# Two-layer patch transformer with windowed causal attention, FP8 MLP, int8 projection

A Trainium2 kernel in raw Bass, and a series of changes to it. Each change is traced through the code, then its result is given.

The kernel embeds 1,024 patch tokens as eight 128-token tiles, handled as two halves of four tiles, and then runs attention, an FP8 MLP, a second attention and an int8-quantised projection. The tensor engine fills four `abank` banks that the scalar engine empties and two `dslot` slots that the vector engine empties; `act_full`/`act_emptied` and `dve_full`/`dve_emptied` count every use. The vector engine computes layer statistics, normalisation and all of softmax but the exponential, and orders its own dependent instructions with `settle`, which waits until `dve_step` has reached the number of steps issued so far. Pool raises the variance to the power -0.5 and adds the output bias, while SP loads the weights and stores `y` two tiles at a time. `ot` and `y` are views into `patches`, whose contents are no longer needed after the embedding.

## The inputs

The reference program's inputs, by name, type and shape:

~~~text
x: float32 [64, 3, 64, 64]
L0_tok_W: float32 [256, 768]
L0_tok_b: float32 [256]
L0_tok_pos_emb: float32 [16, 256]
L0_attn_Q_w: float32 [16, 256, 64]
L0_attn_Q_b: float32 [16, 64]
L0_attn_K_w: float32 [16, 256, 64]
L0_attn_K_b: float32 [16, 64]
L0_attn_V_w: float32 [16, 256, 64]
L0_attn_V_b: float32 [16, 64]
L0_attn_O_w: float32 [16, 64, 256]
L0_attn_O_b: float32 [256]
L0_ffn_w1: float32 [1024, 256]
L0_ffn_b1: float32 [1024]
L0_ffn_w2: float32 [256, 1024]
L0_ffn_b2: float32 [256]
L1_attn_W_qkv: float32 [256, 3072]
L1_attn_b_qkv: float32 [3072]
L1_attn_W_out: float32 [1024, 256]
L1_attn_b_out: float32 [256]
L1_ffn_rhs: float32 [256, 256]
~~~

## The kernel

This version passes the check below.

~~~python
from contextlib import ExitStack
import numpy as np
import concourse.bass as bass
from concourse import mybir
ALU = mybir.AluOpType
ACT = mybir.ActivationFunctionType
AX = mybir.AxisListType
F32 = mybir.dt.float32
BF16 = mybir.dt.bfloat16
FP16 = mybir.dt.float16
FP8 = mybir.dt.float8e4
P = 128
IMAGES, PATCHES, D, HEADS, DH = 64, 16, 256, 16, 64
TOKENS = IMAGES * PATCHES
TILES = TOKENS // P
HALVES = 2
HT = TILES // HALVES
HALF = HT * P
KD = D // P
FEAT = 3 * 16 * 16
KF = FEAT // P
PAIRS = HEADS // 2
QUADS = HEADS // 4
HDIM = HEADS * DH
FFN = 4 * D
KH = FFN // P
WIN = 32
GROUPS = P // WIN
UNIT = 4 * HT
EPS = 1e-5
NEG_MASK = -100000.0
FAR = -3.0e38
INT8_MAX = 127.0
MAGIC = 1.5 * 2.0 ** 23
A_SETUP = 4
A_FIRST = HT
QK_AT = [0, 8, 14, 20]
V_AT = [4, 24]
T_AT = 28
AV_AT = [12, 18, 32, 34]
A_ATTN = 36
A_FFN = KH + HT
A_BASE = [A_SETUP + A_FIRST]
for uses in (A_ATTN, A_FFN, A_ATTN):
    A_BASE.append(A_BASE[-1] + HALVES * uses)
D_ATTN = PAIRS + HT // 2
D_OUT = HT // 2
D_BASE = [HALVES * D_OUT]
for uses in (D_ATTN, D_OUT, D_ATTN):
    D_BASE.append(D_BASE[-1] + HALVES * uses)
A_RING, D_RING = 4, 2
def build(nc, t):
    with ExitStack() as ctx:
        def sb(name, shape, dt=F32):
            return ctx.enter_context(nc.sbuf_tensor(name, shape, dt))
        def sem(name):
            return ctx.enter_context(nc.semaphore(name))
        patches = sb("patches", [P, KF, TOKENS])
        tok_w = sb("tok_w", [P, KF, D])
        tok_bias = sb("tok_bias", [P, D])
        pos = sb("pos", [P, D])
        wqkv = [sb(f"wqkv{l}", [P, KD, 3 * HDIM]) for l in range(2)]
        wo = [sb(f"wo{l}", [P, PAIRS, D]) for l in range(2)]
        bqkv = [sb(f"bqkv{l}", [P, 3 * PAIRS]) for l in range(2)]
        bq8 = [sb(f"bq8_{l}", [P, PAIRS]) for l in range(2)]
        bo = [sb(f"bo{l}", [P, D]) for l in range(2)]
        w1 = sb("w1", [P, KD, FFN])
        b1 = sb("b1", [P, KH])
        w2 = sb("w2", [P, KH, D])
        w2q = sb("w2q", [P, KH, D], FP8)
        b2 = sb("b2", [P, D])
        b2q = sb("b2q", [P, D], FP16)
        keep = sb("keep", [P, WIN])
        masked = sb("masked", [P, WIN])
        alibi = sb("alibi", [P, HEADS, WIN])
        ident = sb("ident", [P, P])
        identb = sb("identb", [P, P], BF16)
        ones = sb("ones", [P, P])
        h = sb("h", [P, TILES, D])
        xn = sb("xn", [P, HT, D])
        xt = sb("xt", [P, KD, HALF])
        qt = sb("qt", [P, 2, 2, HALF])
        kt = sb("kt", [P, 2, 2, HALF])
        v = sb("v", [P, 2, HT, HDIM // 2])
        ot = patches[:, 0:PAIRS * HALF // TOKENS, :].rearrange("p k (a n) -> p (k a) n", n=HALF)
        S = sb("S", [P, 2, UNIT, WIN])
        pt = sb("pt", [P, 2, UNIT, P])
        rowmax = sb("rowmax", [P, UNIT])
        rowsum = sb("rowsum", [P, UNIT])
        rinv = sb("rinv", [P, UNIT])
        hq = sb("hq", [P, KH, HALF], FP8)
        o16 = sb("o16", [P, 2, D], FP16)
        stats = sb("stats", [P, HT, 6])
        halves = sb("halves", [P, 4, HT])
        idle = sb("idle", [P, 1])
        mean = sb("mean", [P, TILES])
        veps = sb("veps", [P, HT])
        mhalf = sb("mhalf", [P, HT])
        rstd = sb("rstd", [P, TILES])
        rT = sb("rT", [P, KD, D])
        rmax = sb("rmax", [P, KD])
        rscale = sb("rscale", [P, KD])
        rrec = sb("rrec", [P, KD])
        rqT = sb("rqT", [P, KD, D], BF16)
        rdiag = sb("rdiag", [P, KD, P])
        rq = sb("rq", [P, KD, D], BF16)
        rsb = sb("rsb", [P, D])
        amax = sb("amax", [P, HT])
        tscale = sb("tscale", [P, HT])
        trec = sb("trec", [P, HT])
        xq = sb("xq", [P, HT, D], BF16)
        xqT = sb("xqT", [P, KD, HALF], BF16)
        scaled = sb("scaled", [P, 2, D])
        y = patches[:, KF - 2:KF, :].rearrange("p k (i d) -> p (k i) d", d=D)
        abank = [ctx.enter_context(nc.psum_tensor(f"abank{i}", [P, 512], F32)) for i in range(A_RING)]
        dslot = [ctx.enter_context(nc.psum_tensor(f"dslot{i}", [P, 2, 512], F32)) for i in range(D_RING)]
        act_full = sem("act_full")
        act_emptied = sem("act_emptied")
        dve_full = sem("dve_full")
        dve_emptied = sem("dve_emptied")
        dve_step = sem("dve_step")
        shifted = sem("shifted")
        exped = sem("exped")
        pt_ready = sem("pt_ready")
        xn_ready = sem("xn_ready")
        xq_ready = sem("xq_ready")
        var_ready = sem("var_ready")
        rstd_ready = sem("rstd_ready")
        h_biased = sem("h_biased")
        y_ready = sem("y_ready")
        y_out = sem("y_out")
        pool_step = sem("pool_step")
        consts = sem("consts")
        setup = sem("setup")
        rq_ready = sem("rq_ready")
        tokb_ready = sem("tokb_ready")
        loaded = {}
        loads = [
            ("rT", rT[:, :, :], t["rT"]), ("tok_w", tok_w[:, :, :], t["tok_w"]),
            ("patches0", patches[:, :, 0:HALF], t["patches"][:, :, 0:HALF]),
            ("tok_bias", tok_bias[:, :], t["tok_bias"]), ("pos", pos[:, :], t["pos"]),
            ("patches1", patches[:, :, HALF:TOKENS], t["patches"][:, :, HALF:TOKENS]),
            ("bqkv0", bqkv[0][:, :], t["bqkv0"]), ("wqkv0", wqkv[0][:, :, :], t["wqkv0"]),
            ("keep", keep[:, :], t["keep"]), ("masked", masked[:, :], t["masked"]),
            ("bo0", bo[0][:, :], t["bo0"]), ("wo0", wo[0][:, :, :], t["wo0"]),
            ("w2", w2[:, :, :], t["w2"]), ("b2", b2[:, :], t["b2"]),
            ("w1", w1[:, :, :], t["w1"]), ("b1", b1[:, :], t["b1"]),
            ("bqkv1", bqkv[1][:, :], t["bqkv1"]), ("wqkv1", wqkv[1][:, :, :], t["wqkv1"]),
            ("alibi", alibi[:, :, :], t["alibi"]),
            ("bo1", bo[1][:, :], t["bo1"]), ("wo1", wo[1][:, :, :], t["wo1"]),
        ]
        for name, _, _ in loads:
            loaded[name] = sem("ld_" + name)
        block = ctx.enter_context(nc.Block())
        @block.sync
        def _(sp):
            for name, dst, src in loads:
                sp.dma_start(dst, src).then_inc(loaded[name], 16)
            out = t["out"].rearrange("(t p) d -> p t d", p=P)
            for i in range(TILES // 2):
                sp.wait_ge(y_ready, 2 * i + 2)
                sp.dma_start(out[:, 2 * i:2 * i + 2, :], y[:, 2 * i:2 * i + 2, :]).then_inc(y_out, 16)
            sp.wait_ge(y_out, 16 * (TILES // 2))
        @block.gpsimd
        def _(pool):
            pool.memset(ident[:, :], 0.0).then_inc(pool_step, 1)
            pool.wait_ge(pool_step, 1)
            pool.affine_select(out=ident[:, :], in_=ident[:, :], compare_op=ALU.not_equal, fill=1.0, base=0,
                               pattern=[[-1, P]], channel_multiplier=1).then_inc(pool_step, 1)
            pool.wait_ge(pool_step, 2)
            pool.tensor_copy(identb[:, :], ident[:, :]).then_inc(consts, 1)
            pool.memset(ones[:, :], 1.0).then_inc(consts, 1)
            pool.memset(mhalf[:, :], -0.5).then_inc(consts, 1)
            pool.memset(pt[:, 0, :, :], 0.0).then_inc(consts, 1)
            pool.memset(pt[:, 1, :, :], 0.0).then_inc(consts, 1)
            pool.wait_ge(loaded["tok_bias"], 16)
            pool.wait_ge(loaded["pos"], 16)
            pool.tensor_tensor(tok_bias[:, :], tok_bias[:, :], pos[:, :], ALU.add).then_inc(tokb_ready, 1)
            pool.wait_ge(consts, 3)
            def power(k, half):
                pool.wait_ge(var_ready, k + 1)
                pool.tensor_tensor(rstd[:, bass.ds(half * HT, HT)], veps[:, :], mhalf[:, :], ALU.pow)\
                    .then_inc(rstd_ready, 1)
            def attention(layer, stage):
                pool.wait_ge(loaded[f"bo{layer}"], 16)
                with pool.Fori(0, HALVES) as half:
                    pool.wait_ge(xn_ready, half + (2 * stage + 1))
                    for i in range(HT):
                        at = h[:, bass.ds(half * HT + i, 1), :]
                        last = pool.tensor_tensor(at, at, bo[layer][:, :].rearrange("p (a d) -> p a d", a=1),
                                                  ALU.add)
                    last.then_inc(h_biased, 1)
                    power(half + (2 * stage + 2), half)
            for half in range(HALVES):
                power(half, half)
            attention(0, 0)
            for half in range(HALVES):
                power(half + 4, half)
            attention(1, 2)
        @block.tensor
        def _(pe):
            def a_use(n, at):
                if not (isinstance(n, int) and n < A_RING):
                    pe.wait_ge(act_emptied, n + (1 - A_RING))
                return abank[at % A_RING]
            def d_use(n, at):
                if not (isinstance(n, int) and n < D_RING):
                    pe.wait_ge(dve_emptied, n + (1 - D_RING))
                return dslot[at % D_RING]
            def transposes(n, at):
                for i in range(HT):
                    bank = a_use(n + i, at + i)
                    for k in range(KD):
                        mm = pe.transpose(bank[:, k * P:(k + 1) * P], xn[:, i, k * P:(k + 1) * P], ident[:, :])
                    mm.then_inc(act_full, 1)
            pe.wait_ge(consts, 2)
            pe.wait_ge(rq_ready, 2)
            for k in range(KD):
                bank = a_use(k, k)[:, 0:D // 2].bitcast(BF16)
                for c in range(KD):
                    mm = pe.transpose(bank[:, c * P:(c + 1) * P], rqT[:, c, k * P:(k + 1) * P], identb[:, :])
                mm.then_inc(act_full, 1)
            for c in range(KD):
                pe.matmul(a_use(KD + c, KD + c)[:, 0:P], ones[:, :], rdiag[:, c, :], start=True, stop=True)\
                    .then_inc(act_full, 1)
            pe.wait_ge(loaded["tok_w"], 16)
            for half in range(HALVES):
                pe.wait_ge(loaded[f"patches{half}"], 16)
                for s in range(D_OUT):
                    slot = d_use(half * D_OUT + s, s)
                    for e in range(2):
                        i = half * HT + 2 * s + e
                        for k in range(KF):
                            mm = pe.matmul(slot[:, e, 0:D], patches[:, k, i * P:(i + 1) * P], tok_w[:, k, :],
                                           start=(k == 0), stop=(k == KF - 1))
                    mm.then_inc(dve_full, 1)
            pe.wait_ge(xn_ready, 1)
            transposes(A_SETUP, A_SETUP)
            def attention(layer, stage):
                pe.wait_ge(loaded[f"wqkv{layer}"], 16)
                pe.wait_ge(loaded[f"wo{layer}"], 16)
                w, wout = wqkv[layer], wo[layer]
                with pe.Fori(0, HALVES) as half:
                    a0 = half * A_ATTN + A_BASE[stage]
                    d0 = half * D_ATTN + D_BASE[stage]
                    def project_qk(q):
                        at = QK_AT[q]
                        for j in range(2):
                            for which in range(2):
                                bank = a_use(a0 + at, at)
                                col = which * HDIM + (2 * q + j) * P
                                for k in range(KD):
                                    mm = pe.matmul(bank[:, :], w[:, k, col:col + P], xt[:, k, :],
                                                   start=(k == 0), stop=(k == KD - 1))
                                mm.then_inc(act_full, 1)
                                at += 1
                    def project_v(c):
                        for i in range(HT):
                            at = V_AT[c] + i
                            bank = a_use(a0 + at, at)
                            col = 2 * HDIM + c * (HDIM // 2)
                            for k in range(KD):
                                mm = pe.matmul(bank[:, :], xt[:, k, i * P:(i + 1) * P],
                                               w[:, k, col:col + HDIM // 2], start=(k == 0), stop=(k == KD - 1))
                            mm.then_inc(act_full, 1)
                    def scores(q):
                        pe.wait_ge(act_emptied, a0 + (QK_AT[q] + 4))
                        for j in range(2):
                            slot = d_use(d0 + (2 * q + j), j)
                            for e in range(2):
                                lo = e * DH
                                for i in range(HT):
                                    cols = slice(i * P, (i + 1) * P)
                                    mm = pe.matmul(slot[:, e, cols], qt[lo:lo + DH, q % 2, j, cols],
                                                   kt[lo:lo + DH, q % 2, j, cols], start=True, stop=True)
                            mm.then_inc(dve_full, 1)
                    def attend(q):
                        pe.wait_ge(act_emptied, a0 + (V_AT[q // 2] + HT))
                        pe.wait_ge(pt_ready, half * QUADS + ((stage // 2) * HALVES * QUADS + q + 1))
                        for j in range(2):
                            at = AV_AT[q] + j
                            bank = a_use(a0 + at, at)
                            for e in range(2):
                                head = (4 * q + 2 * j + e) % (HEADS // 2)
                                for i in range(HT):
                                    mm = pe.matmul(bank[e * DH:(e + 1) * DH, i * P:(i + 1) * P],
                                                   v[:, q // 2, i, head * DH:(head + 1) * DH],
                                                   pt[:, q % 2, (2 * j + e) * HT + i, :], start=True, stop=True)
                            mm.then_inc(act_full, 1)
                    pe.wait_ge(act_emptied, a0)
                    project_qk(0)
                    project_v(0)
                    scores(0)
                    for q in range(1, QUADS):
                        project_qk(q)
                        scores(q)
                        if q < QUADS - 1:
                            attend(q - 1)
                    project_v(1)
                    pe.wait_ge(xn_ready, half + (2 * stage + 2))
                    transposes(a0 + T_AT, T_AT)
                    attend(2)
                    attend(3)
                    pe.wait_ge(act_emptied, a0 + A_ATTN)
                    for s in range(D_OUT):
                        slot = d_use(d0 + (PAIRS + s), s)
                        for e in range(2):
                            i = 2 * s + e
                            for k in range(PAIRS):
                                mm = pe.matmul(slot[:, e, 0:D], ot[:, k, i * P:(i + 1) * P], wout[:, k, :],
                                               start=(k == 0), stop=(k == PAIRS - 1))
                        mm.then_inc(dve_full, 1)
            def mlp(stage):
                pe.wait_ge(loaded["w1"], 16)
                for half in range(HALVES):
                    a0 = half * A_FFN + A_BASE[stage]
                    d0 = half * D_OUT + D_BASE[stage]
                    pe.wait_ge(act_emptied, a0)
                    for f in range(KH):
                        bank = a_use(a0 + f, f)
                        for k in range(KD):
                            mm = pe.matmul(bank[:, :], w1[:, k, f * P:(f + 1) * P], xt[:, k, :],
                                           start=(k == 0), stop=(k == KD - 1))
                        mm.then_inc(act_full, 1)
                    pe.wait_ge(xn_ready, half + (2 * stage + 2))
                    transposes(a0 + KH, KH)
                    pe.wait_ge(act_emptied, a0 + KH)
                    for s in range(D_OUT):
                        slot = d_use(d0 + s, s)
                        pe.wait_ge(setup, 1)
                        for e in range(2):
                            i = 2 * s + e
                            for f in range(KH):
                                mm = pe.matmul(slot[:, e, 0:D], hq[:, f, i * P:(i + 1) * P], w2q[:, f, :],
                                               start=(f == 0), stop=(f == KH - 1))
                        mm.then_inc(dve_full, 1)
            attention(0, 0)
            mlp(1)
            attention(1, 2)
            for half in range(HALVES):
                a0 = A_BASE[3] + half * HT
                pe.wait_ge(xq_ready, half + 1)
                for i in range(HT):
                    bank = a_use(a0 + i, i)[:, 0:D // 2].bitcast(BF16)
                    for k in range(KD):
                        mm = pe.transpose(bank[:, k * P:(k + 1) * P], xq[:, i, k * P:(k + 1) * P], identb[:, :])
                    mm.then_inc(act_full, 1)
                for s in range(D_OUT):
                    slot = d_use(D_BASE[3] + half * D_OUT + s, s)
                    pe.wait_ge(act_emptied, a0 + 2 * s + 2)
                    for e in range(2):
                        i = 2 * s + e
                        for k in range(KD):
                            mm = pe.matmul(slot[:, e, 0:D], xqT[:, k, i * P:(i + 1) * P], rq[:, k, :],
                                           start=(k == 0), stop=(k == KD - 1))
                    mm.then_inc(dve_full, 1)
        @block.scalar
        def _(act):
            def empty(n, at, dst, func=ACT.Copy, cols=None, **kw):
                act.wait_ge(act_full, n + 1)
                src = abank[at % A_RING][:, :] if cols is None else cols(abank[at % A_RING])
                act.activation(dst, src, func, **kw).then_inc(act_emptied, 1)
            def empty_transposes(n, at):
                for i in range(HT):
                    empty(n + i, at + i, xt[:, :, i * P:(i + 1) * P],
                          cols=lambda bank: bank[:, 0:D].rearrange("p (k n) -> p k n", k=KD))
            for k in range(KD):
                empty(k, k, rq[:, k, :], cols=lambda bank: bank[:, 0:D // 2].bitcast(BF16))
            for c in range(KD):
                empty(KD + c, KD + c, rsb[:, c * P:(c + 1) * P], cols=lambda bank: bank[:, 0:P])
            empty_transposes(A_SETUP, A_SETUP)
            def attention(layer, stage):
                act.wait_ge(loaded[f"bqkv{layer}"], 16)
                act.wait_ge(setup, 2 + layer)
                with act.Fori(0, HALVES) as half:
                    a0 = half * A_ATTN + A_BASE[stage]
                    def empty_qk(q, j):
                        pair, at = 2 * q + j, QK_AT[q] + 2 * j
                        empty(a0 + at, at, qt[:, q % 2, j, :], ACT.Identity,
                              bias=bq8[layer][:, pair:pair + 1], scale=DH ** -0.5)
                        empty(a0 + (at + 1), at + 1, kt[:, q % 2, j, :], ACT.Identity,
                              bias=bqkv[layer][:, PAIRS + pair:PAIRS + pair + 1])
                    def empty_v(c):
                        for i in range(HT):
                            at = V_AT[c] + i
                            empty(a0 + at, at, v[:, c, i, :])
                    def exp(q):
                        act.wait_ge(shifted, half * QUADS + ((stage // 2) * HALVES * QUADS + q + 1))
                        act.activation(S[:, q % 2, :, :], S[:, q % 2, :, :], ACT.Exp).then_inc(exped, 1)
                    def empty_o(q):
                        for j in range(2):
                            pair, at = 2 * q + j, AV_AT[q] + j
                            empty(a0 + at, at, ot[:, pair, :], ACT.Identity,
                                  bias=bqkv[layer][:, 2 * PAIRS + pair:2 * PAIRS + pair + 1])
                    empty_qk(0, 0)
                    empty_qk(0, 1)
                    empty_v(0)
                    for q in range(1, QUADS):
                        empty_qk(q, 0)
                        exp(q - 1)
                        empty_qk(q, 1)
                        if q < QUADS - 1:
                            empty_o(q - 1)
                    empty_v(1)
                    exp(3)
                    empty_transposes(a0 + T_AT, T_AT)
                    empty_o(2)
                    empty_o(3)
            attention(0, 0)
            act.wait_ge(loaded["b1"], 16)
            for half in range(HALVES):
                a0 = half * A_FFN + A_BASE[1]
                for f in range(KH):
                    empty(a0 + f, f, hq[:, f, :], ACT.Relu, bias=b1[:, f:f + 1], saturate=False)
                empty_transposes(a0 + KH, KH)
            attention(1, 2)
            for half in range(HALVES):
                a0 = A_BASE[3] + half * HT
                for i in range(HT):
                    empty(a0 + i, i, xqT[:, :, i * P:(i + 1) * P],
                          cols=lambda bank: bank[:, 0:D // 2].bitcast(BF16).rearrange("p (k n) -> p k n", k=KD))
        @block.vector
        def _(dve):
            done = [0, 0]
            def step(ins):
                done[1] += 1
                ins.then_inc(dve_step, 1)
            def settle(off=0):
                dve.wait_ge(dve_step, off + (done[0] + done[1]))
            dve.wait_ge(loaded["rT"], 16)
            step(dve.tensor_reduce(rmax[:, :], rT[:, :, :], AX.X, ALU.max, apply_absolute_value=True))
            settle()
            step(dve.tensor_scalar(rscale[:, :], rmax[:, :], 1e-12, 1.0 / INT8_MAX, ALU.max, ALU.mult))
            settle()
            step(dve.reciprocal(rrec[:, :], rscale[:, :]))
            settle()
            for c in range(KD):
                step(dve.tensor_scalar(rT[:, c, :], rT[:, c, :], rrec[:, c:c + 1], MAGIC, ALU.mult, ALU.add))
            settle()
            step(dve.tensor_scalar(rT[:, :, :], rT[:, :, :], MAGIC + INT8_MAX, MAGIC - INT8_MAX,
                                   ALU.min, ALU.max))
            settle()
            dve.tensor_scalar(rqT[:, :, :], rT[:, :, :], MAGIC, None, ALU.subtract).then_inc(rq_ready, 1)
            dve.wait_ge(consts, 1)
            for c in range(KD):
                last = dve.tensor_scalar(rdiag[:, c, :], ident[:, :], rscale[:, c:c + 1], None, ALU.mult)
            last.then_inc(rq_ready, 1)
            def hold():
                dve.memset(idle[:, :], 0.0)
            def statistics(half):
                settle(off_of[0])
                hold()
                for i in range(HT):
                    step(dve.bn_stats(stats[:, i, :], h[:, bass.ds(half * HT + i, 1), :]))
                settle(off_of[0])
                m_even, m_odd, q_even, q_odd = (stats[:, :, c] for c in (1, 4, 2, 5))
                total, diff, square, spread = (halves[:, c, :] for c in range(4))
                step(dve.tensor_tensor(total, m_even, m_odd, ALU.add))
                step(dve.tensor_tensor(diff, m_even, m_odd, ALU.subtract))
                step(dve.scalar_tensor_tensor(out=square, in0=q_even, scalar=D * EPS, in1=q_odd,
                                              op0=ALU.add, op1=ALU.add))
                settle(off_of[0])
                step(dve.tensor_scalar(mean[:, bass.ds(half * HT, HT)], total, 0.5, None, ALU.mult))
                step(dve.scalar_tensor_tensor(out=spread, in0=diff, scalar=0.25, in1=diff,
                                              op0=ALU.mult, op1=ALU.mult))
                settle(off_of[0])
                dve.scalar_tensor_tensor(out=veps[:, :], in0=square, scalar=1.0 / D, in1=spread,
                                         op0=ALU.mult, op1=ALU.add).then_inc(var_ready, 1)
            def normalise(k, half):
                settle(off_of[0])
                dve.wait_ge(rstd_ready, k + 1)
                hold()
                for i in range(HT):
                    last = dve.tensor_scalar(xn[:, i, :], h[:, bass.ds(half * HT + i, 1), :],
                                             mean[:, bass.ds(half * HT + i, 1)],
                                             rstd[:, bass.ds(half * HT + i, 1)], ALU.subtract, ALU.mult)
                last.then_inc(xn_ready, 1)
            off_of = [0]
            dve.wait_ge(tokb_ready, 1)
            for half in range(HALVES):
                for s in range(D_OUT):
                    dve.wait_ge(dve_full, half * D_OUT + s + 1)
                    for e in range(2):
                        ins = dve.tensor_tensor(h[:, half * HT + 2 * s + e, :], dslot[s][:, e, 0:D],
                                                tok_bias[:, :], ALU.add)
                        if e == 0:
                            step(ins)
                    ins.then_inc(dve_emptied, 1)
                dve.wait_ge(dve_emptied, (half + 1) * D_OUT)
                statistics(half)
                if half == 0:
                    normalise(0, 0)
            dve.wait_ge(loaded["w2"], 16)
            dve.tensor_copy(w2q[:, :, :], w2[:, :, :], saturate=False).then_inc(setup, 1)
            for layer in range(2):
                dve.wait_ge(loaded[f"bqkv{layer}"], 16)
                dve.tensor_scalar(bq8[layer][:, :], bqkv[layer][:, 0:PAIRS], DH ** -0.5, None, ALU.mult)\
                    .then_inc(setup, 1)
            dve.wait_ge(loaded["b2"], 16)
            dve.tensor_copy(b2q[:, :], b2[:, :]).then_inc(setup, 1)
            def attention(layer, stage, steps):
                done[0] += done[1]
                done[1] = 0
                if layer == 0:
                    dve.wait_ge(loaded["keep"], 16)
                    dve.wait_ge(loaded["masked"], 16)
                    dve.wait_ge(consts, 5)
                else:
                    dve.wait_ge(loaded["alibi"], 16)
                with dve.Fori(0, HALVES) as half:
                    a0 = half * A_ATTN + A_BASE[stage]
                    d0 = half * D_ATTN + D_BASE[stage]
                    off = half * steps
                    off_of[0] = off
                    def softmax_shift(q):
                        s = S[:, q % 2, :, :]
                        for j in range(2):
                            dve.wait_ge(dve_full, d0 + (2 * q + j + 1))
                            for g in range(GROUPS):
                                rows = slice(g * WIN, (g + 1) * WIN)
                                src = dslot[j][rows, :, :].rearrange("p e (i k) -> p e i k", k=P)[:, :, :, rows]
                                dst = S[rows, q % 2, j * 2 * HT:(j + 1) * 2 * HT, :]\
                                    .rearrange("p (e i) k -> p e i k", e=2)
                                if layer == 0:
                                    m = keep[rows, :].rearrange("p (e i k) -> p e i k", e=1, i=1)\
                                        .broadcast_to([WIN, 2, HT, WIN])
                                else:
                                    head = 4 * q + 2 * j
                                    m = alibi[rows, head:head + 2, :].rearrange("p e (i k) -> p e i k", i=1)\
                                        .broadcast_to([WIN, 2, HT, WIN])
                                ins = dve.tensor_tensor(dst, src, m, ALU.mult if layer == 0 else ALU.add)
                                if g < GROUPS - 1:
                                    step(ins)
                            ins.then_inc(dve_emptied, 1)
                        dve.wait_ge(dve_emptied, d0 + (2 * q + 2))
                        if layer == 0:
                            settle(off)
                            m = masked[:, :].rearrange("p (u k) -> p u k", u=1).broadcast_to([P, UNIT, WIN])
                            step(dve.tensor_tensor(s, s, m, ALU.add))
                        settle(off)
                        step(dve.tensor_reduce(rowmax[:, :], s, AX.X, ALU.max))
                        settle(off)
                        m = rowmax[:, :].rearrange("p (u k) -> p u k", k=1).broadcast_to([P, UNIT, WIN])
                        dve.tensor_tensor(s, s, m, ALU.subtract).then_inc(shifted, 1)
                    def softmax_finish(q):
                        unit = half * QUADS + ((stage // 2) * HALVES * QUADS + q + 1)
                        s = S[:, q % 2, :, :]
                        dve.wait_ge(exped, unit)
                        step(dve.tensor_reduce(rowsum[:, :], s, AX.X, ALU.add))
                        settle(off)
                        step(dve.reciprocal(rinv[:, :], rowsum[:, :]))
                        settle(off)
                        m = rinv[:, :].rearrange("p (u k) -> p u k", k=1).broadcast_to([P, UNIT, WIN])
                        step(dve.tensor_tensor(s, s, m, ALU.mult))
                        settle(off)
                        reader = AV_AT[q - 2] if q >= 2 else AV_AT[q + 2] - A_ATTN
                        dve.wait_ge(act_full, a0 + (reader + 2))
                        for g in range(GROUPS):
                            rows = slice(g * WIN, (g + 1) * WIN)
                            last = dve.transpose(pt[rows, q % 2, :, rows], S[rows, q % 2, :, :])
                        last.then_inc(pt_ready, 1)
                    for q in range(QUADS):
                        softmax_shift(q)
                        softmax_finish(q)
                        if q == 1:
                            normalise(half + (2 * stage + 1), 1 - half)
                    dve.wait_ge(h_biased, half + (layer * HALVES + 1))
                    for s in range(D_OUT):
                        dve.wait_ge(dve_full, d0 + (PAIRS + s + 1))
                        for e in range(2):
                            at = h[:, bass.ds(half * HT + 2 * s + e, 1), :]
                            ins = dve.tensor_tensor(at, dslot[s][:, e:e + 1, 0:D], at, ALU.add)
                            if e == 0:
                                step(ins)
                        ins.then_inc(dve_emptied, 1)
                    dve.wait_ge(dve_emptied, d0 + D_ATTN)
                    statistics(half)
                assert done[1] == steps, done
                done[1] *= HALVES
            attention(0, 0, QUADS * 11 + D_OUT + HT + 5)
            done[0] += done[1]
            done[1] = 0
            dve.wait_ge(setup, 4)
            off_of[0] = 0
            for half in range(HALVES):
                d0 = half * D_OUT + D_BASE[1]
                normalise(half + 3, 1 - half)
                for s in range(D_OUT):
                    dve.wait_ge(dve_full, d0 + (s + 1))
                    for e in range(2):
                        ins = dve.tensor_tensor(o16[:, e, :], dslot[s][:, e, 0:D], b2q[:, :], ALU.add)
                        step(ins) if e == 0 else ins.then_inc(dve_emptied, 1)
                    dve.wait_ge(dve_emptied, d0 + (s + 1))
                    settle(off_of[0])
                    for e in range(2):
                        at = h[:, bass.ds(half * HT + 2 * s + e, 1), :]
                        step(dve.tensor_tensor(at, at, o16[:, e:e + 1, :], ALU.add))
                    settle(off_of[0])
                statistics(half)
            attention(1, 2, QUADS * 10 + D_OUT + HT + 5)
            off_of[0] = 0
            for half in range(HALVES):
                if half == 1:
                    dve.wait_ge(act_full, A_BASE[3] + HT)
                    normalise(7, 1)
                dve.wait_ge(xn_ready, 7 + half)
                step(dve.tensor_reduce(amax[:, :], xn[:, :, :], AX.X, ALU.max, apply_absolute_value=True))
                settle()
                step(dve.tensor_scalar(tscale[:, :], amax[:, :], 1e-12, 1.0 / INT8_MAX, ALU.max, ALU.mult))
                settle()
                step(dve.reciprocal(trec[:, :], tscale[:, :]))
                settle()
                for i in range(HT):
                    step(dve.tensor_scalar(xn[:, i, :], xn[:, i, :], trec[:, i:i + 1], MAGIC,
                                           ALU.mult, ALU.add))
                settle()
                step(dve.tensor_scalar(xn[:, :, :], xn[:, :, :], MAGIC + INT8_MAX, MAGIC - INT8_MAX,
                                       ALU.min, ALU.max))
                settle()
                dve.tensor_scalar(xq[:, :, :], xn[:, :, :], MAGIC, None, ALU.subtract).then_inc(xq_ready, 1)
                if half == 0:
                    dve.wait_ge(act_emptied, A_SETUP)
                for s in range(D_OUT):
                    n = D_BASE[3] + half * D_OUT + s
                    dve.wait_ge(dve_full, n + 1)
                    for e in range(2):
                        ins = dve.scalar_tensor_tensor(out=scaled[:, e, :], in0=dslot[s][:, e, 0:D],
                                                       scalar=tscale[:, 2 * s + e:2 * s + e + 1],
                                                       in1=rsb[:, :], op0=ALU.mult, op1=ALU.mult)
                        step(ins) if e == 0 else ins.then_inc(dve_emptied, 1)
                    dve.wait_ge(dve_emptied, n + 1)
                    settle()
                    for e in range(2):
                        i = half * HT + 2 * s + e
                        ins = dve.tensor_tensor(y[:, i, :], scaled[:, e, :], h[:, i, :], ALU.add)
                        ins.then_inc(y_ready, 1)
                    if s == 0 or half == 0:
                        dve.wait_ge(y_ready, half * HT + 2 * s + 2)
def kernel(**inputs):
    import concourse.bacc as bacc
    from concourse.bass_utils import run_bass_kernel_spmd
    x = {k: np.asarray(a) for k, a in inputs.items()}
    def chunks(w):
        return w.reshape(-1, P, w.shape[1]).transpose(1, 0, 2)
    def rows(b):
        return np.broadcast_to(b.reshape(1, -1), (P, b.size))
    def columns(b):
        return b.reshape(-1, P).T
    img = x["x"].reshape(IMAGES, 3, 4, 16, 4, 16)
    arrays = {
        "patches": chunks(img.transpose(1, 3, 5, 0, 2, 4).reshape(FEAT, TOKENS)),
        "tok_w": chunks(x["L0_tok_W"].T),
        "tok_bias": rows(x["L0_tok_b"]),
        "pos": np.tile(x["L0_tok_pos_emb"], (P // PATCHES, 1)),
    }
    l0 = [x[f"L0_attn_{n}_w"].transpose(1, 0, 2).reshape(D, HDIM) for n in "QKV"]
    arrays["wqkv0"] = chunks(np.concatenate(l0, axis=1))
    arrays["bqkv0"] = columns(np.concatenate([x[f"L0_attn_{n}_b"].reshape(-1) for n in "QKV"]))
    arrays["wo0"] = chunks(x["L0_attn_O_w"].reshape(HDIM, D))
    arrays["bo0"] = rows(x["L0_attn_O_b"])
    l1 = x["L1_attn_W_qkv"].reshape(D, HEADS, 3, DH).transpose(0, 2, 1, 3).reshape(D, 3 * HDIM)
    arrays["wqkv1"] = chunks(l1)
    arrays["bqkv1"] = columns(x["L1_attn_b_qkv"].reshape(HEADS, 3, DH).transpose(1, 0, 2).reshape(-1))
    arrays["wo1"] = chunks(x["L1_attn_W_out"])
    arrays["bo1"] = rows(x["L1_attn_b_out"])
    arrays["w1"] = chunks(x["L0_ffn_w1"].T)
    arrays["b1"] = columns(x["L0_ffn_b1"])
    arrays["w2"] = chunks(x["L0_ffn_w2"].T)
    arrays["b2"] = rows(x["L0_ffn_b2"])
    arrays["rT"] = chunks(x["L1_ffn_rhs"].T)
    f32 = np.float32
    q, k = np.arange(P)[:, None] % WIN, np.arange(WIN)[None, :]
    same, causal = q // PATCHES == k // PATCHES, q >= k
    arrays["keep"] = (same & causal).astype(f32)
    arrays["masked"] = np.where(same, np.where(causal, f32(0), f32(NEG_MASK)), f32(FAR))
    slopes = f32(2) ** (-np.linspace(1.0, 8.0, HEADS, dtype=f32))
    distance = -np.abs(q - k).astype(f32)
    arrays["alibi"] = np.where((same & causal)[:, None, :], slopes[None, :, None] * distance[:, None, :], f32(FAR))
    arrays = {n: np.ascontiguousarray(a) for n, a in arrays.items()}
    nc = bacc.Bacc("TRN2", target_bir_lowering=False, num_devices=1)
    t = {n: nc.dram_tensor(n + "_dram", a.shape, mybir.dt.from_np(a.dtype), kind="ExternalInput").ap()
         for n, a in arrays.items()}
    t["out"] = nc.dram_tensor("out_dram", (TOKENS, D), F32, kind="ExternalOutput").ap()
    build(nc, t)
    r = run_bass_kernel_spmd(nc, [{n + "_dram": a for n, a in arrays.items()}], core_ids=[0])
    return r.results[0]["out_dram"].reshape(IMAGES, PATCHES, D)
~~~

## The check

Each version is built for the chip and then run in the instruction-level simulator with its race detector on. The run must end, and the outputs must be finite and agree with the reference within bounds. A version can fail by a data race (a PSUM bank conflict among them), a semaphore race, a deadlock, NaN or inf, wrong values, a read of memory that it has not written, or a refusal by the build. The simulator fills memory that was never written with NaN and refuses most reads of bytes that still belong to an earlier tile.

## Change 1, to the kernel above

~~~diff
--- before.py
+++ after.py
@@ -91,9 +91,7 @@
         hq = sb("hq", [P, KH, HALF], FP8)
         o16 = sb("o16", [P, 2, D], FP16)
         stats = sb("stats", [P, HT, 6])
-        halves = sb("halves", [P, 4, HT])
-        idle = sb("idle", [P, 1])
-        mean = sb("mean", [P, TILES])
+        mv = sb("mv", [P, TILES, 2])
         veps = sb("veps", [P, HT])
         mhalf = sb("mhalf", [P, HT])
         rstd = sb("rstd", [P, TILES])
@@ -111,7 +109,7 @@
         xq = sb("xq", [P, HT, D], BF16)
         xqT = sb("xqT", [P, KD, HALF], BF16)
         scaled = sb("scaled", [P, 2, D])
-        y = patches[:, KF - 2:KF, :].rearrange("p k (i d) -> p (k i) d", d=D)
+        y = sb("y", [P, HT, D])
         abank = [ctx.enter_context(nc.psum_tensor(f"abank{i}", [P, 512], F32)) for i in range(A_RING)]
         dslot = [ctx.enter_context(nc.psum_tensor(f"dslot{i}", [P, 2, 512], F32)) for i in range(D_RING)]
         act_full = sem("act_full")
@@ -327,7 +325,6 @@
                     pe.wait_ge(act_emptied, a0 + KH)
                     for s in range(D_OUT):
                         slot = d_use(d0 + s, s)
-                        pe.wait_ge(setup, 1)
                         for e in range(2):
                             i = 2 * s + e
                             for f in range(KH):
@@ -408,7 +405,7 @@
                     empty_o(3)
             attention(0, 0)
             act.wait_ge(loaded["b1"], 16)
-            for half in range(HALVES):
+            with act.Fori(0, HALVES) as half:
                 a0 = half * A_FFN + A_BASE[1]
                 for f in range(KH):
                     empty(a0 + f, f, hq[:, f, :], ACT.Relu, bias=b1[:, f:f + 1], saturate=False)
@@ -445,34 +442,21 @@
             for c in range(KD):
                 last = dve.tensor_scalar(rdiag[:, c, :], ident[:, :], rscale[:, c:c + 1], None, ALU.mult)
             last.then_inc(rq_ready, 1)
-            def hold():
-                dve.memset(idle[:, :], 0.0)
             def statistics(half):
                 settle(off_of[0])
-                hold()
                 for i in range(HT):
                     step(dve.bn_stats(stats[:, i, :], h[:, bass.ds(half * HT + i, 1), :]))
                 settle(off_of[0])
-                m_even, m_odd, q_even, q_odd = (stats[:, :, c] for c in (1, 4, 2, 5))
-                total, diff, square, spread = (halves[:, c, :] for c in range(4))
-                step(dve.tensor_tensor(total, m_even, m_odd, ALU.add))
-                step(dve.tensor_tensor(diff, m_even, m_odd, ALU.subtract))
-                step(dve.scalar_tensor_tensor(out=square, in0=q_even, scalar=D * EPS, in1=q_odd,
-                                              op0=ALU.add, op1=ALU.add))
+                for i in range(HT):
+                    step(dve.bn_aggr(mv[:, bass.ds(half * HT + i, 1), :], stats[:, i, :]))
                 settle(off_of[0])
-                step(dve.tensor_scalar(mean[:, bass.ds(half * HT, HT)], total, 0.5, None, ALU.mult))
-                step(dve.scalar_tensor_tensor(out=spread, in0=diff, scalar=0.25, in1=diff,
-                                              op0=ALU.mult, op1=ALU.mult))
-                settle(off_of[0])
-                dve.scalar_tensor_tensor(out=veps[:, :], in0=square, scalar=1.0 / D, in1=spread,
-                                         op0=ALU.mult, op1=ALU.add).then_inc(var_ready, 1)
+                dve.tensor_scalar(veps[:, :], mv[:, bass.ds(half * HT, HT), 1:2], EPS, None, ALU.add)\
+                    .then_inc(var_ready, 1)
             def normalise(k, half):
-                settle(off_of[0])
                 dve.wait_ge(rstd_ready, k + 1)
-                hold()
                 for i in range(HT):
                     last = dve.tensor_scalar(xn[:, i, :], h[:, bass.ds(half * HT + i, 1), :],
-                                             mean[:, bass.ds(half * HT + i, 1)],
+                                             mv[:, bass.ds(half * HT + i, 1), 0:1],
                                              rstd[:, bass.ds(half * HT + i, 1)], ALU.subtract, ALU.mult)
                 last.then_inc(xn_ready, 1)
             off_of = [0]
@@ -577,12 +561,13 @@
                     statistics(half)
                 assert done[1] == steps, done
                 done[1] *= HALVES
-            attention(0, 0, QUADS * 11 + D_OUT + HT + 5)
+            attention(0, 0, QUADS * 11 + 2 + 2 * HT)
+            MLP_STEPS = 2 * HT + 2 * HT + 2
             done[0] += done[1]
             done[1] = 0
             dve.wait_ge(setup, 4)
-            off_of[0] = 0
-            for half in range(HALVES):
+            with dve.Fori(0, HALVES) as half:
+                off_of[0] = half * MLP_STEPS
                 d0 = half * D_OUT + D_BASE[1]
                 normalise(half + 3, 1 - half)
                 for s in range(D_OUT):
~~~

The change gives `y` its own `HT`-tile buffer, replaces the hand-built statistics with `bn_aggr` into `mv`, drops `hold`, the `settle` in `normalise` and the `setup` wait in `mlp`, and turns two MLP loops into `Fori`. Two things are to be checked: whether `y` fits in SBUF and covers every tile index used on it, and whether the `settle` targets built from `MLP_STEPS` match the `dve_step` increments made.

`sb("y", [P, HT, D])` asks for 4 × 256 × 4 = 4,096 bytes per partition and is the last SBUF tensor that `build` allocates. Ahead of it, the tensors of 1 KiB or more take 208,896 bytes, with 49,152 for the two `wqkv`, 24,576 for `patches` and 16,384 each for the `wo` pair, `v` and `pt`. The smaller ones, including the 64-byte `mv`, add 2,824. The Trainium skill's page "SBUF — State Buffer" gives about 208 KiB usable per partition, 212,992 bytes. So at most 1,272 bytes remain, and `y` does not fit. Its four tiles would not cover `y[:, i, :]` either, since `i` runs to 7.

One MLP trip makes 3 × 2 steps in its slot loop and 8 in `statistics`, 14 in all, while `MLP_STEPS` is 18, so a `settle` of the second trip would wait for four increments too many. The second `attention` call still passes 51 where 50 steps are traced. Both faults lie in the vector block, and the build stops at `y` before any engine block is traced.

Verdict: the build refuses it.

Result: the version was refused by the build.

~~~text
AssertionError: ran out of SBUF while allocating tensor y (dt.float32[128, 4, 256]); need 4096B, have 960B (base=228384, top=229344)
  line 669, in kernel: build(nc, t)
  line 112, in build: y = sb("y", [P, HT, D])
  line 55, in sb: return ctx.enter_context(nc.sbuf_tensor(name, shape, dt))
~~~

## Change 2, to the kernel above

~~~diff
--- before.py
+++ after.py
@@ -327,7 +327,6 @@
                     pe.wait_ge(act_emptied, a0 + KH)
                     for s in range(D_OUT):
                         slot = d_use(d0 + s, s)
-                        pe.wait_ge(setup, 1)
                         for e in range(2):
                             i = 2 * s + e
                             for f in range(KH):
@@ -408,7 +407,7 @@
                     empty_o(3)
             attention(0, 0)
             act.wait_ge(loaded["b1"], 16)
-            for half in range(HALVES):
+            with act.Fori(0, HALVES) as half:
                 a0 = half * A_FFN + A_BASE[1]
                 for f in range(KH):
                     empty(a0 + f, f, hq[:, f, :], ACT.Relu, bias=b1[:, f:f + 1], saturate=False)
~~~

The change removes the tensor engine's wait on `setup` in `mlp` and turns the scalar engine's MLP loop over halves into `act.Fori`. Two things are to be checked: whether the copy into `w2q` is ordered before the matmuls that read it, and whether the `act_full` targets and `abank` choices built from the register `half` match the order in which `mlp` fills the banks.

Only `dve.tensor_copy(w2q[:, :, :], ...)` writes `w2q`, and its completion raises `setup`; two `bq8` writes and the `b2q` copy bring the count to 4. The vector engine passes `dve.wait_ge(setup, 4)` before its MLP loop. The first `normalise` there makes the fourth increment of `xn_ready`, after one in the embedding and two in `attention(0, 0)`. The tensor engine awaits `half + (2 * stage + 2)`, which is 4 and then 5, ahead of the matmuls that read `w2q`. The copy is finished when they start.

`A_BASE[1]` is 80 and `A_FFN` is 12. Per half, `mlp` fills eight banks for `f` and four for transposes, so `act_full` goes from 80 to 92 and on to 104. The scalar loop's `a0` is 80, then 92, and `empty` awaits 81 to 92, then 93 to 104. Both engines pick `abank[at % A_RING]` from the same static `f` or `KH + i`, and 80 and 12 are multiples of 4. No destination or bias in the body is indexed by `half`, so one traced body serves both trips.

Verdict: it passes the check.

Result: the version passed the check.

## Change 3, on top of change 2

~~~diff
--- before.py
+++ after.py
@@ -91,9 +91,7 @@
         hq = sb("hq", [P, KH, HALF], FP8)
         o16 = sb("o16", [P, 2, D], FP16)
         stats = sb("stats", [P, HT, 6])
-        halves = sb("halves", [P, 4, HT])
-        idle = sb("idle", [P, 1])
-        mean = sb("mean", [P, TILES])
+        mv = sb("mv", [P, TILES, 2])
         veps = sb("veps", [P, HT])
         mhalf = sb("mhalf", [P, HT])
         rstd = sb("rstd", [P, TILES])
@@ -194,7 +192,7 @@
             for half in range(HALVES):
                 power(half, half)
             attention(0, 0)
-            for half in range(HALVES):
+            with pool.Fori(0, HALVES) as half:
                 power(half + 4, half)
             attention(1, 2)
         @block.tensor
@@ -312,7 +310,8 @@
                         mm.then_inc(dve_full, 1)
             def mlp(stage):
                 pe.wait_ge(loaded["w1"], 16)
-                for half in range(HALVES):
+                pe.wait_ge(setup, 1)
+                with pe.Fori(0, HALVES) as half:
                     a0 = half * A_FFN + A_BASE[stage]
                     d0 = half * D_OUT + D_BASE[stage]
                     pe.wait_ge(act_emptied, a0)
@@ -444,34 +443,21 @@
             for c in range(KD):
                 last = dve.tensor_scalar(rdiag[:, c, :], ident[:, :], rscale[:, c:c + 1], None, ALU.mult)
             last.then_inc(rq_ready, 1)
-            def hold():
-                dve.memset(idle[:, :], 0.0)
             def statistics(half):
                 settle(off_of[0])
-                hold()
                 for i in range(HT):
                     step(dve.bn_stats(stats[:, i, :], h[:, bass.ds(half * HT + i, 1), :]))
                 settle(off_of[0])
-                m_even, m_odd, q_even, q_odd = (stats[:, :, c] for c in (1, 4, 2, 5))
-                total, diff, square, spread = (halves[:, c, :] for c in range(4))
-                step(dve.tensor_tensor(total, m_even, m_odd, ALU.add))
-                step(dve.tensor_tensor(diff, m_even, m_odd, ALU.subtract))
-                step(dve.scalar_tensor_tensor(out=square, in0=q_even, scalar=D * EPS, in1=q_odd,
-                                              op0=ALU.add, op1=ALU.add))
+                for i in range(HT):
+                    step(dve.bn_aggr(mv[:, bass.ds(half * HT + i, 1), :], stats[:, i, :]))
                 settle(off_of[0])
-                step(dve.tensor_scalar(mean[:, bass.ds(half * HT, HT)], total, 0.5, None, ALU.mult))
-                step(dve.scalar_tensor_tensor(out=spread, in0=diff, scalar=0.25, in1=diff,
-                                              op0=ALU.mult, op1=ALU.mult))
-                settle(off_of[0])
-                dve.scalar_tensor_tensor(out=veps[:, :], in0=square, scalar=1.0 / D, in1=spread,
-                                         op0=ALU.mult, op1=ALU.add).then_inc(var_ready, 1)
+                dve.tensor_scalar(veps[:, :], mv[:, bass.ds(half * HT, HT), 1:2], EPS, None, ALU.add)\
+                    .then_inc(var_ready, 1)
             def normalise(k, half):
-                settle(off_of[0])
                 dve.wait_ge(rstd_ready, k + 1)
-                hold()
                 for i in range(HT):
                     last = dve.tensor_scalar(xn[:, i, :], h[:, bass.ds(half * HT + i, 1), :],
-                                             mean[:, bass.ds(half * HT + i, 1)],
+                                             mv[:, bass.ds(half * HT + i, 1), 0:1],
                                              rstd[:, bass.ds(half * HT + i, 1)], ALU.subtract, ALU.mult)
                 last.then_inc(xn_ready, 1)
             off_of = [0]
@@ -576,12 +562,13 @@
                     statistics(half)
                 assert done[1] == steps, done
                 done[1] *= HALVES
-            attention(0, 0, QUADS * 11 + D_OUT + HT + 5)
+            attention(0, 0, QUADS * 11 + 2 + 2 * HT)
+            MLP_STEPS = 3 * D_OUT + 2 * HT
             done[0] += done[1]
             done[1] = 0
             dve.wait_ge(setup, 4)
-            off_of[0] = 0
-            for half in range(HALVES):
+            with dve.Fori(0, HALVES) as half:
+                off_of[0] = half * MLP_STEPS
                 d0 = half * D_OUT + D_BASE[1]
                 normalise(half + 3, 1 - half)
                 for s in range(D_OUT):
@@ -596,7 +583,9 @@
                         step(dve.tensor_tensor(at, at, o16[:, e:e + 1, :], ALU.add))
                     settle(off_of[0])
                 statistics(half)
-            attention(1, 2, QUADS * 10 + D_OUT + HT + 5)
+            assert done[1] == MLP_STEPS, done
+            done[1] *= HALVES
+            attention(1, 2, QUADS * 10 + 2 + 2 * HT)
             off_of[0] = 0
             for half in range(HALVES):
                 if half == 1:
~~~

The change computes mean and variance with `bn_aggr` into `mv`, removes `hold` and the `settle` in `normalise`, and turns the remaining MLP loops over halves into `Fori` loops. Two things are to be checked: whether `rstd_ready` alone orders the writes of `mv` before `normalise` reads them, and whether `MLP_STEPS` and the scaling of `done[1]` match the `dve_step` increments of each trip.

In `statistics`, four `bn_aggr` steps write one half's tiles of `mv`, and `settle(off_of[0])` waits for them on the vector queue before `veps` is written and `var_ready` raised. Pool's `power(k, half)` awaits `var_ready` at k + 1 and then raises `rstd_ready`. `normalise(k, half)` awaits `rstd_ready` at k + 1, so round k of the statistics is complete. Rounds and normalisations both run k from 0 to 7 over alternating halves, so the `mv` tiles match. Round k also awaited the writes of the `h` tiles before `bn_stats` read them, and `hold` wrote only `idle`, which nothing reads.

An MLP trip makes one `o16` step and two `h` steps per slot, 6 for two slots, and 4 + 4 in `statistics`. That is 14, the value of `3 * D_OUT + 2 * HT` and of the assertion. The second trip's offset is 14, and `done[1] *= HALVES` books 28. The attention trips step 44 + 2 + 8 = 54 and 40 + 2 + 8 = 50 times, the numbers passed. Every target in the `Fori` bodies is linear in `half`, so both trips await their own counts.

Verdict: it passes the check.

Result: the version passed the check.

## Change 4, on top of change 3

~~~diff
--- before.py
+++ after.py
@@ -109,7 +109,7 @@
         xq = sb("xq", [P, HT, D], BF16)
         xqT = sb("xqT", [P, KD, HALF], BF16)
         scaled = sb("scaled", [P, 2, D])
-        y = patches[:, KF - 2:KF, :].rearrange("p k (i d) -> p (k i) d", d=D)
+        y = patches[:, KF - 1, :].rearrange("p (i d) -> p i d", d=D)
         abank = [ctx.enter_context(nc.psum_tensor(f"abank{i}", [P, 512], F32)) for i in range(A_RING)]
         dslot = [ctx.enter_context(nc.psum_tensor(f"dslot{i}", [P, 2, 512], F32)) for i in range(D_RING)]
         act_full = sem("act_full")
@@ -157,7 +157,8 @@
             out = t["out"].rearrange("(t p) d -> p t d", p=P)
             for i in range(TILES // 2):
                 sp.wait_ge(y_ready, 2 * i + 2)
-                sp.dma_start(out[:, 2 * i:2 * i + 2, :], y[:, 2 * i:2 * i + 2, :]).then_inc(y_out, 16)
+                at = (2 * i) % HT
+                sp.dma_start(out[:, 2 * i:2 * i + 2, :], y[:, at:at + 2, :]).then_inc(y_out, 16)
             sp.wait_ge(y_out, 16 * (TILES // 2))
         @block.gpsimd
         def _(pool):
@@ -563,7 +564,7 @@
                 assert done[1] == steps, done
                 done[1] *= HALVES
             attention(0, 0, QUADS * 11 + 2 + 2 * HT)
-            MLP_STEPS = 3 * D_OUT + 2 * HT
+            MLP_STEPS = 2 * HT + 2 * HT + 2
             done[0] += done[1]
             done[1] = 0
             dve.wait_ge(setup, 4)
@@ -583,7 +584,7 @@
                         step(dve.tensor_tensor(at, at, o16[:, e:e + 1, :], ALU.add))
                     settle(off_of[0])
                 statistics(half)
-            assert done[1] == MLP_STEPS, done
+            assert done[1] == 3 * 2 + 2 * HT, done
             done[1] *= HALVES
             attention(1, 2, QUADS * 10 + 2 + 2 * HT)
             off_of[0] = 0
@@ -618,9 +619,11 @@
                         step(ins) if e == 0 else ins.then_inc(dve_emptied, 1)
                     dve.wait_ge(dve_emptied, n + 1)
                     settle()
+                    if half == 1:
+                        dve.wait_ge(y_out, 16 * (s + 1))
                     for e in range(2):
-                        i = half * HT + 2 * s + e
-                        ins = dve.tensor_tensor(y[:, i, :], scaled[:, e, :], h[:, i, :], ALU.add)
+                        i = 2 * s + e
+                        ins = dve.tensor_tensor(y[:, i, :], scaled[:, e, :], h[:, half * HT + i, :], ALU.add)
                         ins.then_inc(y_ready, 1)
                     if s == 0 or half == 0:
                         dve.wait_ge(y_ready, half * HT + 2 * s + 2)
~~~

The change shrinks `y` to four tiles in the last chunk of `patches`, reuses them for the second half behind a wait on `y_out`, and rewrites `MLP_STEPS` and its assertion. Two things are to be checked: whether `y_out` reaching `16 * (s + 1)` means that the store reading those tiles has finished, and whether `MLP_STEPS` equals the `dve_step` increments of one MLP trip.

Every store adds 16 to the one semaphore `y_out`. SP issues store 0 at `y_ready` 2 and store 1 at 4, with no wait on `y_out` between them, so both can be in flight when the vector engine awaits 16 in half 1. The Trainium skill's page "DMA: Bandwidth & Descriptors" says that a later transfer's early engine completions can fill such a shared count. The wait therefore does not show that store 0 has finished. This hazard lies in the last loop, behind the MLP.

An MLP trip makes 3 steps in each of two slots and 8 in `statistics`: 14, which the assertion accepts. `MLP_STEPS` is 18. Let B be the count before the loop. Trip 0 has offset 0, its waits pass, and it ends at B + 14. In trip 1 the first `o16` add steps to B + 15, and `settle(off_of[0])` then awaits B + 18 + 1. Only vector `step` instructions raise `dve_step`, and all remaining ones stand behind this wait on the same queue. The count stays four short, so the vector engine waits for itself forever.

Verdict: it deadlocks.

Result: the version deadlocked.

~~~text
DeadlockException: Deadlock detected!
simulate(): machine quiescent with 38 timeline(s) still parked — deadlock:
  Core 0: DVE waits for an instruction of its own.
  The program has branches, so an instruction said to be still to come may never run.
  Core 0: DVE is stuck at I-2872 (FusedRegOps, just before kernel.py:584): dve_step (Sem104) is 149 and must be >= 153. DVE I-2249 (
~~~

## Change 5, on top of change 3

~~~diff
--- before.py
+++ after.py
@@ -310,8 +310,7 @@
                         mm.then_inc(dve_full, 1)
             def mlp(stage):
                 pe.wait_ge(loaded["w1"], 16)
-                pe.wait_ge(setup, 1)
-                with pe.Fori(0, HALVES) as half:
+                for half in range(HALVES):
                     a0 = half * A_FFN + A_BASE[stage]
                     d0 = half * D_OUT + D_BASE[stage]
                     pe.wait_ge(act_emptied, a0)
~~~

The change unrolls the tensor engine's loop over halves in `mlp` into a Python loop and removes the wait on `setup` in front of it. Two things are to be checked: whether the copy into `w2q` is ordered before the matmuls that read it, and whether the unrolled `a_use` and `d_use` counts agree with the scalar and vector engines' `Fori` loops.

The copy into `w2q` makes the first of four `setup` increments, all attached to vector instructions. `dve.wait_ge(setup, 4)` stands before `with dve.Fori(0, HALVES) as half:`, so the copy is complete before `normalise(half + 3, 1 - half)` runs. That call brings `xn_ready` from 3 to 4: one increment came from the embedding and two from `attention(0, 0)`. `mlp(1)` awaits `xn_ready` at 4 for half 0 and at 5 for half 1, above every matmul that reads `w2q`. The chain from copy to matmul needs no direct wait.

Before `mlp`, `act_full` has received 4 + 4 + 2 × 36 = 80 increments and `dve_full` 4 + 2 × 10 = 24. The unrolled halves use n = 80 to 91 and 92 to 103 in `a_use`, and 24, 25, then 26, 27 in `d_use`. The scalar loop forms `a0` as 80 and 92 and awaits 81 to 104. The vector loop forms `d0` as 24 and 26 and awaits 25 to 28. Each use is emptied once, and `a_use` and `d_use` wait for n - 3 and n - 1. Banks and slots come from static `f`, `KH + i` and `s` on both sides.

Verdict: it passes the check.

Result: the version passed the check.

## Change 6, to the kernel above

~~~diff
--- before.py
+++ after.py
@@ -327,7 +327,6 @@
                     pe.wait_ge(act_emptied, a0 + KH)
                     for s in range(D_OUT):
                         slot = d_use(d0 + s, s)
-                        pe.wait_ge(setup, 1)
                         for e in range(2):
                             i = 2 * s + e
                             for f in range(KH):
~~~

The change removes the tensor engine's wait on `setup` before the second MLP matmuls, which read `w2q`. Two things are to be checked: whether the copy into `w2q` has completed before the vector engine's `normalise(half + 3, 1 - half)` raises `xn_ready`, and whether the `xn_ready` target that `mlp` awaits before those matmuls can be reached only through that increment.

On the vector engine `dve.tensor_copy(w2q[:, :, :], ...)` carries `.then_inc(setup, 1)`, the two `bq8` instructions carry one each, and the `b2q` copy carries the fourth. No other instruction raises `setup`. An increment attached to an engine instruction fires on its completion. `dve.wait_ge(setup, 4)` therefore holds the vector engine until the copy into `w2q` is finished, and `normalise(half + 3, 1 - half)` comes after that wait.

`xn_ready` rises only by `last.then_inc(xn_ready, 1)` in `normalise`. `normalise(0, 0)` makes it 1, the two trips of `attention(0, 0)` call it at `q == 1` and make it 2 and 3, and the MLP loop makes it 4 and 5. `mlp(1)` awaits `half + (2 * stage + 2)`, which is 4 for half 0 and 5 for half 1, so half 0 cannot pass before the first MLP `normalise`. The transposes and the matmuls with `w2q[:, f, :]` as moving operand follow this wait in the tensor engine's stream, and matmuls start in program order. The reads are ordered behind the copy.

Verdict: it passes the check.

Result: the version passed the check.

## Change 7, on top of change 3

~~~diff
--- before.py
+++ after.py
@@ -82,7 +82,7 @@
         qt = sb("qt", [P, 2, 2, HALF])
         kt = sb("kt", [P, 2, 2, HALF])
         v = sb("v", [P, 2, HT, HDIM // 2])
-        ot = patches[:, 0:PAIRS * HALF // TOKENS, :].rearrange("p k (a n) -> p (k a) n", n=HALF)
+        ot = sb("ot", [P, PAIRS, HALF])
         S = sb("S", [P, 2, UNIT, WIN])
         pt = sb("pt", [P, 2, UNIT, P])
         rowmax = sb("rowmax", [P, UNIT])
@@ -109,7 +109,7 @@
         xq = sb("xq", [P, HT, D], BF16)
         xqT = sb("xqT", [P, KD, HALF], BF16)
         scaled = sb("scaled", [P, 2, D])
-        y = patches[:, KF - 2:KF, :].rearrange("p k (i d) -> p (k i) d", d=D)
+        y = sb("y", [P, HT, D])
         abank = [ctx.enter_context(nc.psum_tensor(f"abank{i}", [P, 512], F32)) for i in range(A_RING)]
         dslot = [ctx.enter_context(nc.psum_tensor(f"dslot{i}", [P, 2, 512], F32)) for i in range(D_RING)]
         act_full = sem("act_full")
@@ -157,7 +157,8 @@
             out = t["out"].rearrange("(t p) d -> p t d", p=P)
             for i in range(TILES // 2):
                 sp.wait_ge(y_ready, 2 * i + 2)
-                sp.dma_start(out[:, 2 * i:2 * i + 2, :], y[:, 2 * i:2 * i + 2, :]).then_inc(y_out, 16)
+                at = (2 * i) % HT
+                sp.dma_start(out[:, 2 * i:2 * i + 2, :], y[:, at:at + 2, :]).then_inc(y_out, 16)
             sp.wait_ge(y_out, 16 * (TILES // 2))
         @block.gpsimd
         def _(pool):
@@ -563,7 +564,7 @@
                 assert done[1] == steps, done
                 done[1] *= HALVES
             attention(0, 0, QUADS * 11 + 2 + 2 * HT)
-            MLP_STEPS = 3 * D_OUT + 2 * HT
+            MLP_STEPS = 2 * HT + 2 * HT + 2
             done[0] += done[1]
             done[1] = 0
             dve.wait_ge(setup, 4)
@@ -583,7 +584,7 @@
                         step(dve.tensor_tensor(at, at, o16[:, e:e + 1, :], ALU.add))
                     settle(off_of[0])
                 statistics(half)
-            assert done[1] == MLP_STEPS, done
+            assert done[1] == 3 * 2 + 2 * HT, done
             done[1] *= HALVES
             attention(1, 2, QUADS * 10 + 2 + 2 * HT)
             off_of[0] = 0
@@ -618,9 +619,11 @@
                         step(ins) if e == 0 else ins.then_inc(dve_emptied, 1)
                     dve.wait_ge(dve_emptied, n + 1)
                     settle()
+                    if half == 1:
+                        dve.wait_ge(y_out, 16 * (s + 1))
                     for e in range(2):
-                        i = half * HT + 2 * s + e
-                        ins = dve.tensor_tensor(y[:, i, :], scaled[:, e, :], h[:, i, :], ALU.add)
+                        i = 2 * s + e
+                        ins = dve.tensor_tensor(y[:, i, :], scaled[:, e, :], h[:, half * HT + i, :], ALU.add)
                         ins.then_inc(y_ready, 1)
                     if s == 0 or half == 0:
                         dve.wait_ge(y_ready, half * HT + 2 * s + 2)
~~~

The change moves `ot` and `y` out of `patches` into their own buffers, gives `y` four tiles reused behind a wait on `y_out`, and rewrites `MLP_STEPS` and its assertion. Two things are to be checked: whether all the SBUF tensors, with the new `ot` and `y`, fit in a partition, and whether `MLP_STEPS` equals the `dve_step` increments of one MLP trip.

`sb("ot", [P, PAIRS, HALF])` takes 8 × 512 × 4 = 16,384 bytes per partition and is allocated before `S`, `pt` and `hq`. Up to `hq` the sizes are 49,152 for the two `wqkv`, 24,576 for `patches`, 65,536 for the `wo` pair, `v`, `pt` and `ot`, and 40,960 for `qt`, `kt`, `w1`, `w2` and `h`. `xn`, `xt` and `S` add 12,288, `tok_w` 6,144, tensors of 1 or 2 KiB 9,216, and the small ones 2,528. The sum is 210,400. DMA descriptors reserve 16 KiB of a partition's 224 KiB, which leaves about 212,992 bytes. So at most 2,592 remain, `hq` needs 8 × 512 × 1 = 4,096, and the build ends at `hq`, before the further 4,096 bytes of `y` are asked for.

An MLP trip makes 3 × 2 steps in the slot loop and 8 in `statistics`, 14 in all, and the assertion compares with 14. `MLP_STEPS` is 18, so the second trip's first `settle` would await four increments that no instruction ahead of it makes. That fault needs a running kernel, and the allocation is refused first.

Verdict: the build refuses it.

Result: the version was refused by the build.

~~~text
AssertionError: ran out of SBUF while allocating tensor hq (dt.float8e4[128, 8, 512]); need 4096B, have 2432B (base=226912, top=229344)
  line 675, in kernel: build(nc, t)
  line 91, in build: hq = sb("hq", [P, KH, HALF], FP8)
  line 55, in sb: return ctx.enter_context(nc.sbuf_tensor(name, shape, dt))
~~~

## Change 8, on top of change 3

~~~diff
--- before.py
+++ after.py
@@ -109,7 +109,7 @@
         xq = sb("xq", [P, HT, D], BF16)
         xqT = sb("xqT", [P, KD, HALF], BF16)
         scaled = sb("scaled", [P, 2, D])
-        y = patches[:, KF - 2:KF, :].rearrange("p k (i d) -> p (k i) d", d=D)
+        y = sb("y", [P, HT, D])
         abank = [ctx.enter_context(nc.psum_tensor(f"abank{i}", [P, 512], F32)) for i in range(A_RING)]
         dslot = [ctx.enter_context(nc.psum_tensor(f"dslot{i}", [P, 2, 512], F32)) for i in range(D_RING)]
         act_full = sem("act_full")
@@ -157,7 +157,8 @@
             out = t["out"].rearrange("(t p) d -> p t d", p=P)
             for i in range(TILES // 2):
                 sp.wait_ge(y_ready, 2 * i + 2)
-                sp.dma_start(out[:, 2 * i:2 * i + 2, :], y[:, 2 * i:2 * i + 2, :]).then_inc(y_out, 16)
+                at = (2 * i) % HT
+                sp.dma_start(out[:, 2 * i:2 * i + 2, :], y[:, at:at + 2, :]).then_inc(y_out, 16)
             sp.wait_ge(y_out, 16 * (TILES // 2))
         @block.gpsimd
         def _(pool):
@@ -326,6 +327,7 @@
                     pe.wait_ge(act_emptied, a0 + KH)
                     for s in range(D_OUT):
                         slot = d_use(d0 + s, s)
+                        pe.wait_ge(setup, 1)
                         for e in range(2):
                             i = 2 * s + e
                             for f in range(KH):
@@ -406,7 +408,7 @@
                     empty_o(3)
             attention(0, 0)
             act.wait_ge(loaded["b1"], 16)
-            with act.Fori(0, HALVES) as half:
+            for half in range(HALVES):
                 a0 = half * A_FFN + A_BASE[1]
                 for f in range(KH):
                     empty(a0 + f, f, hq[:, f, :], ACT.Relu, bias=b1[:, f:f + 1], saturate=False)
@@ -563,12 +565,12 @@
                 assert done[1] == steps, done
                 done[1] *= HALVES
             attention(0, 0, QUADS * 11 + 2 + 2 * HT)
-            MLP_STEPS = 3 * D_OUT + 2 * HT
+            MLP_STEPS = 2 * HT + 2 * HT + 2
             done[0] += done[1]
             done[1] = 0
             dve.wait_ge(setup, 4)
-            with dve.Fori(0, HALVES) as half:
-                off_of[0] = half * MLP_STEPS
+            off_of[0] = 0
+            for half in range(HALVES):
                 d0 = half * D_OUT + D_BASE[1]
                 normalise(half + 3, 1 - half)
                 for s in range(D_OUT):
@@ -583,7 +585,7 @@
                         step(dve.tensor_tensor(at, at, o16[:, e:e + 1, :], ALU.add))
                     settle(off_of[0])
                 statistics(half)
-            assert done[1] == MLP_STEPS, done
+            assert done[1] == 3 * 2 + 2 * HT, done
             done[1] *= HALVES
             attention(1, 2, QUADS * 10 + 2 + 2 * HT)
             off_of[0] = 0
@@ -618,9 +620,11 @@
                         step(ins) if e == 0 else ins.then_inc(dve_emptied, 1)
                     dve.wait_ge(dve_emptied, n + 1)
                     settle()
+                    if half == 1:
+                        dve.wait_ge(y_out, 16 * (s + 1))
                     for e in range(2):
-                        i = half * HT + 2 * s + e
-                        ins = dve.tensor_tensor(y[:, i, :], scaled[:, e, :], h[:, i, :], ALU.add)
+                        i = 2 * s + e
+                        ins = dve.tensor_tensor(y[:, i, :], scaled[:, e, :], h[:, half * HT + i, :], ALU.add)
                         ins.then_inc(y_ready, 1)
                     if s == 0 or half == 0:
                         dve.wait_ge(y_ready, half * HT + 2 * s + 2)
~~~

The change gives `y` its own four-tile buffer reused behind a wait on `y_out`, unrolls the scalar and vector engines' MLP loops, repeats the `setup` wait per slot, and rewrites the step assertion. Two things are to be checked: whether all the SBUF tensors, with the new `y`, fit in a partition, and whether `done[1]` after the unrolled loop equals the count that the assertion states.

`sb("y", [P, HT, D])` needs 4 × 256 × 4 = 4,096 bytes per partition, and `y` held no bytes of its own as a view into `patches`. All other tensors are allocated before it: 49,152 for `wqkv`, 24,576 for `patches`, 49,152 for the `wo` pair, `v` and `pt`, 40,960 for `qt`, `kt`, `w1`, `w2` and `h`, 16,384 for `xn`, `xt`, `S` and `hq`, 6,144 for `tok_w`, 22,528 for tensors of 1 or 2 KiB, and 2,824 for the small ones. That is 211,720. Of a partition's 224 KiB, 16 KiB are reserved for DMA descriptors, which leaves about 212,992 bytes. At most 1,272 remain, so the build is refused at `y`.

The vector loop is now `for half in range(HALVES)`, so both halves are traced. Each makes 3 × 2 steps in the slot loop and 8 in `statistics`, so `done[1]` ends at 28, while `assert done[1] == 3 * 2 + 2 * HT, done` states 14. That assertion would fail as well, but it stands in the vector block, which is traced only after every tensor has its place.

Verdict: the build refuses it.

Result: the version was refused by the build.

~~~text
AssertionError: ran out of SBUF while allocating tensor y (dt.float32[128, 4, 256]); need 4096B, have 960B (base=228384, top=229344)
  line 676, in kernel: build(nc, t)
  line 112, in build: y = sb("y", [P, HT, D])
  line 55, in sb: return ctx.enter_context(nc.sbuf_tensor(name, shape, dt))
~~~
